# A change to a kernel

A Trainium2 kernel in raw Bass for eight cores. Each change is traced through the code before it is run; then its result is given, and at the end why.

## The inputs

From the reference program:

~~~python
kernel_name = 'mk_seq_postln_d1_jaxref_1024_643cee'
def setup_inputs(seed: int = 0):
    np.random.seed(seed)
    _w = jnp.asarray
    def _L0_attn_setup():
        import jax, jax.numpy as jnp
        import numpy as np
        import math
        NUM_HEADS = 8
        D_HEAD = 128
        DEPTH = 1
        LAMBDA_INIT = 0.8 - 0.6 * math.exp(-0.3 * DEPTH)
        EPS = 1e-05
        key = jax.random.key(seed)
        ks = jax.random.split(key, 10)
        B, N, D = (2, 2048, 1024)
        s = 0.02
        return {'X': jax.random.normal(ks[0], (B, N, D), jnp.float32), 'Wq': jax.random.normal(ks[1], (2 * D_HEAD * NUM_HEADS, D), jnp.float32) * s, 'Wk': jax.random.normal(ks[2], (2 * D_HEAD * NUM_HEADS, D), jnp.float32) * s, 'Wv': jax.random.normal(ks[3], (2 * D_HEAD * NUM_HEADS, D), jnp.float32) * s, 'Wo': jax.random.normal(ks[4], (D, 2 * D_HEAD * NUM_HEADS), jnp.float32) * s, 'lambda_q1': jax.random.normal(ks[5], (NUM_HEADS, D_HEAD), jnp.float32) * 0.1, 'lambda_k1': jax.random.normal(ks[6], (NUM_HEADS, D_HEAD), jnp.float32) * 0.1, 'lambda_q2': jax.random.normal(ks[7], (NUM_HEADS, D_HEAD), jnp.float32) * 0.1, 'lambda_k2': jax.random.normal(ks[8], (NUM_HEADS, D_HEAD), jnp.float32) * 0.1, 'rms_scale': jnp.ones((2 * D_HEAD,), jnp.float32)}
    _L0_attn_in = _L0_attn_setup()
    def _L0_ffn_setup():
        import jax, jax.numpy as jnp
        import numpy as np
        B, S, H = (2, 2048, 1024)
        E, K, F_EXP, F_SHARED = (16, 2, 512, 1024)
        key = jax.random.key(seed)
        ks = jax.random.split(key, 9)
        sc = 1.0 / np.sqrt(H)
        scf = 1.0 / np.sqrt(F_EXP)
        scfs = 1.0 / np.sqrt(F_SHARED)
        return {'x': jax.random.normal(ks[0], (B, S, H), dtype=jnp.float32), 'router_w': jax.random.normal(ks[1], (H, E), dtype=jnp.float32) * sc, 'gate_w': jax.random.normal(ks[2], (E, H, F_EXP), dtype=jnp.float32) * sc, 'up_w': jax.random.normal(ks[3], (E, H, F_EXP), dtype=jnp.float32) * sc, 'down_w': jax.random.normal(ks[4], (E, F_EXP, H), dtype=jnp.float32) * scf, 'shared_gate_w': jax.random.normal(ks[5], (H, F_SHARED), dtype=jnp.float32) * sc, 'shared_up_w': jax.random.normal(ks[6], (H, F_SHARED), dtype=jnp.float32) * sc, 'shared_down_w': jax.random.normal(ks[7], (F_SHARED, H), dtype=jnp.float32) * scfs}
    _L0_ffn_in = _L0_ffn_setup()
    _d = {
        "L0_attn_X": _L0_attn_in["X"],
        "L0_attn_Wq": _L0_attn_in["Wq"],
        "L0_attn_Wk": _L0_attn_in["Wk"],
        "L0_attn_Wv": _L0_attn_in["Wv"],
        "L0_attn_Wo": _L0_attn_in["Wo"],
        "L0_attn_lambda_q1": _L0_attn_in["lambda_q1"],
        "L0_attn_lambda_k1": _L0_attn_in["lambda_k1"],
        "L0_attn_lambda_q2": _L0_attn_in["lambda_q2"],
        "L0_attn_lambda_k2": _L0_attn_in["lambda_k2"],
        "L0_attn_rms_scale": _L0_attn_in["rms_scale"],
        "L0_ffn_router_w": _L0_ffn_in["router_w"],
        "L0_ffn_gate_w": _L0_ffn_in["gate_w"],
        "L0_ffn_up_w": _L0_ffn_in["up_w"],
        "L0_ffn_down_w": _L0_ffn_in["down_w"],
        "L0_ffn_shared_gate_w": _L0_ffn_in["shared_gate_w"],
        "L0_ffn_shared_up_w": _L0_ffn_in["shared_up_w"],
        "L0_ffn_shared_down_w": _L0_ffn_in["shared_down_w"],
    }
    _x0 = _d["L0_attn_X"]
    _d["L0_attn_X"] = jax.random.normal(jax.random.fold_in(jax.random.key(seed), 1), (8, 4096, 1024), dtype=_x0.dtype)
    del _x0
    return _d
~~~

## The kernel

This version passes the check below. Parts that the changes do not touch are left out, as marked.

~~~python
import math
import numpy as np
import concourse.bass as bass
import concourse.mybir as mybir
from concourse.bass_utils import run_bass_kernel_spmd
from contextlib import ExitStack
F32 = mybir.dt.float32
BF16 = mybir.dt.bfloat16
AF = mybir.ActivationFunctionType
ALU = mybir.AluOpType
AX = mybir.AxisListType
T = 4096
D = 1024
H = 8
DV = 256
NE = 16
FE = 512
FS = 1024
SCALE = 1.0 / math.sqrt(128.0)
LAMBDA_INIT = 0.8 - 0.6 * math.exp(-0.3)
EPS = 1e-5
NU = H * 32
fIDENT, fONES, fRMSB, fLAM, fBIG = 0, 128, 256, 512, 640
bIDENT, bONES, bSEL = 0, 128, 256
bBIG = bSEL + 2048
# ... lines 26 to 29 left out
bQ = bBIG
bK = [bBIG + 8192, bBIG + 16384]
bV = [bBIG + 24576, bBIG + 32768]
bE1 = [bBIG + 40960, bBIG + 45056, bBIG + 49152]
bE2 = [bBIG + 53248, bBIG + 57344]
bPT = bBIG + 61440
bOST = bPT + 4096
bOTM = bOST + 1024
fD1 = [fBIG + 1024, fBIG + 1040]
fD2 = [fBIG + 1028, fBIG + 1044]
fDEN = [fBIG + 1056, fBIG + 1056 + 16]
fON = [fBIG + 1100, fBIG + 1100 + 256]
fSQ = fBIG + 1100 + 512
bWO = bBIG
bOB = [bWO + 16384, bWO + 24576]
# ... lines 45 to 56 left out
bCT = bG + 512
bRW = bCT + 1024
bCF = bRW + 128
# ... lines 60 to 68 left out
SEMS = (
    "ld_const", "ld_constg", "ones_set", "su_pe", "su_dve", "su_act",
    "ld_xt", "ld_wq", "ld_wk", "ld_wv", "pj_mm", "pj_ev", "pj_out",
    "ld_q", "ld_k", "ld_v", "s_mm", "exps", "dve_self", "act_self", "dens", "c1_done", "comb",
    "tr_mm", "tr_ev", "pv_mm", "epi", "t2_done", "rinv", "otm", "otr", "ose", "ot_out0", "ot_out1",
# ... lines 74 to 82 left out
def build_program():
    nc = bass.Bass("TRN2", target_bir_lowering=False)
    dt = nc.dram_tensor
    E = {}
# ... lines 87 to 93 left out
        E[n] = dt(n, s, F32, kind="ExternalInput").ap()
    E["self"] = dt("self", [NE, NE * 128], F32, kind="ExternalInput").ap()
    E["YT"] = dt("YT", [D, T], F32, kind="ExternalOutput").ap()
    for n, s, d in (("QTh", [2048, T], BF16), ("KTh", [2048, T], BF16), ("VH", [T, 2048], BF16),
                    ("OT", [2048, T], BF16), ("X1F", [D, T], F32), ("X1B", [D, T], BF16)):
        E[n] = dt(n, s, d, kind="Internal").ap()
    with ExitStack() as ctx:
        c = Ctx()
        c.E = E
        c.AB = ctx.enter_context(nc.sbuf_tensor("AB", [128, 73728], BF16))
        c.AF = ctx.enter_context(nc.sbuf_tensor("AFr", [128, 15488], F32))
        c.S1p = ctx.enter_context(nc.psum_tensor("S1p", [128, 1024], F32))
        c.S2p = ctx.enter_context(nc.psum_tensor("S2p", [128, 1024], F32))
        c.trp = [ctx.enter_context(nc.psum_tensor("trp0", [128, 1024], BF16)),
                 ctx.enter_context(nc.psum_tensor("trp1", [128, 1024], BF16))]
        c.ovp = ctx.enter_context(nc.psum_tensor("ovp", [128, 512], F32))
        c.pob = ctx.enter_context(nc.psum_tensor("pob", [128, 1024], BF16))
        S = Ctx()
        S.ld_const, S.ld_constg, S.ones_set, S.su_pe, S.su_dve, S.su_act = [
            ctx.enter_context(nc.semaphore(n)) for n in SEMS[:6]]
        s = {n: ctx.enter_context(nc.semaphore(n)) for n in SEMS[6:]}
        s.update(ld_const=S.ld_const, ld_constg=S.ld_constg, ones_set=S.ones_set,
                 su_pe=S.su_pe, su_dve=S.su_dve, su_act=S.su_act)
        with nc.Block() as block:
            @block.tensor
            def _(e):
                tensor_setup(e, c, s)
                tensor_proj(e, c, s)
                tensor_attn(e, c, s)
                tensor_wo(e, c, s)
                tensor_ffn(e, c, s)
            @block.scalar
            def _(e):
                scalar_setup(e, c, s)
                scalar_proj(e, c, s)
                scalar_attn(e, c, s)
                scalar_wo(e, c, s)
                scalar_ffn(e, c, s)
            @block.vector
            def _(e):
                vector_setup(e, c, s)
                vector_attn(e, c, s)
                vector_wo(e, c, s)
                vector_ffn(e, c, s)
            @block.gpsimd
            def _(e):
                gpsimd_all(e, c, s)
            @block.sync
            def _(e):
                sync_all(e, c, s)
    return nc
def views(c):
    def ab(off, n, p0=0, np_=128):
        return c.AB[p0:p0 + np_, off:off + n]
    def af(off, n, p0=0, np_=128):
        return c.AF[p0:p0 + np_, off:off + n]
    return ab, af
# ... lines 151 to 153 left out
def tensor_setup(e, c, s):
    ab, af = views(c)
    e.wait_ge(s["ld_const"], 16 * 7)
    e.matmul(c.ovp[:, 0:256], af(fONES, 128, 0, 1), af(fSM, DV, 0, 1), start=True, stop=True).then_inc(s["su_pe"], 1)
    e.wait_ge(s["su_dve"], 7)
    e.transpose(c.ovp[0:1, 256:264], af(fLs + 5, 1, 0, 8), af(fIDENT, 8, 0, 8)).then_inc(s["su_pe"], 1)
    e.wait_ge(s["su_dve"], 8)
    e.matmul(c.ovp[:, 264:272], af(fONES, 128, 0, 1), af(fLs + 6, 8, 0, 1), start=True, stop=True).then_inc(s["su_pe"], 1)
def vector_setup(e, c, s):
    ab, af = views(c)
# ... lines 164 to 180 left out
def scalar_setup(e, c, s):
    ab, af = views(c)
    e.wait_ge(s["su_dve"], 5)
    e.activation(af(fLs + 2, 2, 0, 8), af(fLs, 2, 0, 8), AF.Exp).then_inc(s["su_act"], 1)
def tensor_proj(e, c, s):
    ab, af = views(c)
# ... lines 187 to 207 left out
def scalar_proj(e, c, s):
    ab, af = views(c)
    for g in range(384):
        b = 512 * (g % 2)
        if g < 256:
            row, col, src = g // 8, g % 8, c.S1p
        else:
            row, col, src = 32 + (g - 256) // 4, g % 4, c.S2p
        if col == 0 and row >= 1:
            e.wait_ge(s["pj_out"], 16 * row)
        e.wait_ge(s["pj_mm"], g + 1)
        e.copy(ab(bSTG + 512 * col, 512), src[:, b:b + 512]).then_inc(s["pj_ev"], 1)
def tensor_span(e, c, s, u, j):
    ab, af = views(c)
    h, qt = u // 32, u % 32
    if j == 0 and qt == 0:
        e.wait_ge(s["ld_q"], 16 * (h + 1))
        e.wait_ge(s["ld_k"], 16 * (h + 1))
        e.wait_ge(s["ld_v"], 16 * (h + 1))
    for br in range(2):
        Sp = (c.S1p, c.S2p)[br]
        freed = 8 * u + 2 * j + br - 1
        if freed >= 1:
            e.wait_ge(s["exps"], freed)
        for half in range(2):
            mm = e.matmul(Sp[:, 512 * half:512 * half + 512],
                          ab(bQ + 4096 * br + 128 * qt, 128),
                          ab(bK[h % 2] + 4096 * br + 1024 * j + 512 * half, 512), start=True, stop=True)
        mm.then_inc(s["s_mm"], 1)
def tensor_tr(e, c, s, u, ktg):
    ab, af = views(c)
    if ktg == 0:
        e.wait_ge(s["comb"], u + 1)
    n = 4 * u + ktg
    if n >= 2:
        e.wait_ge(s["tr_ev"], n - 1)
    for i in range(8):
        mm = e.transpose(c.trp[ktg % 2][:, 128 * i:128 * i + 128],
                         ab(bE1[u % 3] + 1024 * ktg + 128 * i, 128), ab(bIDENT, 128))
    mm.then_inc(s["tr_mm"], 1)
def tensor_pv(e, c, s, u, half):
    ab, af = views(c)
    h, sl = u // 32, u % 2
    if half == 0 and u >= 1:
        e.wait_ge(s["epi"], u)
    for kt in range(16 * half, 16 * half + 16):
        if kt % 8 == 0:
            e.wait_ge(s["tr_ev"], 4 * u + kt // 8 + 1)
        mm = e.matmul(c.ovp[:, 256 * sl:256 * sl + 256], ab(bPT + 128 * kt, 128),
                      ab(bV[h % 2] + 256 * kt, 256), start=(kt == 0), stop=(kt == 31))
    if half == 1:
        mm.then_inc(s["pv_mm"], 1)
def tensor_attn(e, c, s):
    ab, af = views(c)
    e.wait_ge(s["su_dve"], 9)
    e.wait_ge(s["ld_constg"], 32)
    e.wait_ge(s["pj_ev"], 384)
    for u in range(NU + 4):
        cur, prv = u < NU, 2 <= u <= NU + 1
        if cur:
            tensor_span(e, c, s, u, 0)
        if u >= 4:
            o = u - 4
            e.wait_ge(s["otm"], o + 1)
            if o % 4 == 0 and o >= 4:
                e.wait_ge(s["ose"], o // 2)
            for ch in range(2):
                mm = e.transpose(c.pob[:, 256 * (o % 4) + 128 * ch:256 * (o % 4) + 128 * ch + 128],
                                 ab(bOTM + 256 * (o % 2) + 128 * ch, 128), ab(bIDENT, 128))
            mm.then_inc(s["otr"], 1)
        if prv:
            tensor_tr(e, c, s, u - 2, 0)
        if cur:
            tensor_span(e, c, s, u, 1)
        if prv:
            tensor_tr(e, c, s, u - 2, 1)
            tensor_tr(e, c, s, u - 2, 2)
        if cur:
            tensor_span(e, c, s, u, 2)
        if prv:
            tensor_tr(e, c, s, u - 2, 3)
            tensor_pv(e, c, s, u - 2, 0)
        if cur:
            tensor_span(e, c, s, u, 3)
        if prv:
            tensor_pv(e, c, s, u - 2, 1)
def scalar_attn(e, c, s):
    ab, af = views(c)
    for u in range(NU + 2):
        if u < NU:
            for j in range(4):
                for br in range(2):
                    e.wait_ge(s["s_mm"], 8 * u + 2 * j + br + 1)
                    if j == 0 and br == 0:
                        if u >= 3:
                            e.wait_ge(s["tr_mm"], 4 * (u - 2))
                        if u >= 2:
                            e.wait_ge(s["dens"], u - 1)
                    if j == 0 and br == 1 and u >= 2:
                        e.wait_ge(s["comb"], u - 1)
                    dst = bE1[u % 3] if br == 0 else bE2[u % 2]
                    den = (fD1, fD2)[br][u % 2] + j
                    e.activation(ab(dst + 1024 * j, 1024), (c.S1p, c.S2p)[br][:, :], AF.Exp, scale=SCALE,
                                 accum_out=af(den, 1)).then_inc(s["exps"], 1)
        if u >= 2:
            o = u - 2
            fo = fDEN[o % 2]
            e.wait_ge(s["t2_done"], o + 1)
            e.activation(af(fo + 8, 1), af(fo + 7, 1), AF.Ln).then_inc(s["act_self"], 1)
            e.wait_ge(s["act_self"], o + 1)
            e.activation(af(fo + 9, 1), af(fo + 8, 1), AF.Exp, scale=-0.5).then_inc(s["rinv"], 1)
def vector_dens(e, c, s, u):
    ab, af = views(c)
    h, sl = u // 32, u % 2
    fo = fDEN[sl]
    base = 5 * u
    e.wait_ge(s["exps"], 8 * u + 8)
    e.tensor_reduce(af(fo, 2), c.AF[:, fD1[sl]:fD1[sl] + 8].rearrange("p (b x) -> p b x", b=2),
                    AX.X, ALU.add).then_inc(s["dve_self"], 1)
    n = vector_self_at(u, 0)
    e.wait_ge(s["dve_self"], n + 1)
    e.reciprocal(af(fo + 4, 2), af(fo, 2)).then_inc(s["dve_self"], 1)
    e.wait_ge(s["dve_self"], n + 2)
    e.tensor_tensor(af(fo + 3, 1), af(fo, 1), af(fo + 5, 1), ALU.mult).then_inc(s["dve_self"], 1)
    e.wait_ge(s["dve_self"], n + 3)
    e.tensor_tensor(af(fo + 6, 1), af(fo + 3, 1), af(fLAM + h, 1), ALU.mult).then_inc(s["dens"], 1)
    e.wait_ge(s["dens"], u + 1)
    e.tensor_scalar(ab(bE2[sl], 4096), ab(bE2[sl], 4096), af(fo + 6, 1), None, ALU.mult).then_inc(s["c1_done"], 1)
def vector_self_at(u, part):
    if part == 0:
        return 3 * u + 2 * max(0, u - 1)
    return 3 * min(NU, u + 2) + 2 * u
def vector_epi(e, c, s, u):
    ab, af = views(c)
    sl = u % 2
    fo, fd = fON[sl], fDEN[sl]
    n = vector_self_at(u, 1)
    e.wait_ge(s["dens"], u + 1)
    e.wait_ge(s["pv_mm"], u + 1)
    e.tensor_scalar(af(fo, 256), c.ovp[:, 256 * sl:256 * sl + 256], af(fd + 4, 1), None, ALU.mult).then_inc(s["epi"], 1)
    e.wait_ge(s["epi"], u + 1)
    e.tensor_tensor(af(fSQ, 256), af(fo, 256), af(fo, 256), ALU.mult).then_inc(s["dve_self"], 1)
    e.wait_ge(s["dve_self"], n + 1)
    e.tensor_scalar(af(fSQ, 256), af(fSQ, 256), 1.0 / DV, EPS, ALU.mult, ALU.add,
                    accum_out=af(fd + 7, 1)).then_inc(s["t2_done"], 1)
    e.wait_ge(s["rinv"], u + 1)
    e.tensor_scalar(af(fo, 256), af(fo, 256), af(fd + 9, 1), None, ALU.mult).then_inc(s["dve_self"], 1)
    e.wait_ge(s["dve_self"], n + 2)
    if u >= 2:
        e.wait_ge(s["otr"], u - 1)
    e.tensor_tensor(ab(bOTM + 256 * sl, 256), af(fo, 256), af(fRMSB, 256), ALU.mult).then_inc(s["otm"], 1)
def vector_trev(e, c, s, u, ktg):
    ab, af = views(c)
    e.wait_ge(s["tr_mm"], 4 * u + ktg + 1)
    if ktg == 0 and u >= 1:
        e.wait_ge(s["pv_mm"], u)
    e.tensor_copy(ab(bPT + 1024 * ktg, 1024), c.trp[ktg % 2][:, :]).then_inc(s["tr_ev"], 1)
def vector_attn(e, c, s):
    ab, af = views(c)
    e.wait_ge(s["su_dve"], 9)
    for u in range(NU + 4):
        prv = 2 <= u <= NU + 1
        if u >= 4 and u % 4 == 3:
            grp = (u - 7) // 4
            e.wait_ge(s["otr"], u - 3)
            for ch in range(2):
                if grp >= 1:
                    e.wait_ge(s["ot_out%d" % ch], 16 * grp)
                e.tensor_copy(c.AB[:, bOST + 512 * ch:bOST + 512 * ch + 512].rearrange("p (q x) -> p q x", q=4),
                              c.pob[:, :].rearrange("p (q x) -> p q x", q=4)[:, :, 128 * ch:128 * ch + 128]
                              ).then_inc(s["ose"], 1)
        if prv:
            for ktg in range(3):
                vector_trev(e, c, s, u - 2, ktg)
        if 1 <= u <= NU:
            vector_dens(e, c, s, u - 1)
        if prv:
            vector_trev(e, c, s, u - 2, 3)
            vector_epi(e, c, s, u - 2)
def tensor_wo(e, c, s):
    ab, af = views(c)
    for n in range(8):
        for m in range(8):
            g = 8 * n + m
            if m == 0:
                e.wait_ge(s["ld_ob%d" % (n % 2)], 16 * (n // 2 + 1))
                if n == 0:
                    e.wait_ge(s["ld_wo"], 16)
            if g >= 2:
                e.wait_ge(s["wo_rev"], g - 1)
            for ec in range(16):
                mm = e.matmul(c.S1p[:, 512 * (m % 2):512 * (m % 2) + 512], ab(bWO + 1024 * ec + 128 * m, 128),
                              ab(bOB[n % 2] + 512 * ec, 512), start=(ec == 0), stop=(ec == 15))
            mm.then_inc(s["wo_mm"], 1)
        if n >= 1:
            e.wait_ge(s["stat"], 3 * n)
        else:
            e.wait_ge(s["ones_set"], 1)
        for k in range(8):
            e.wait_ge(s["r_bf"], 8 * n + k + 1)
            e.matmul(c.S2p[:, 0:512], ab(bONES, 128), ab(bRB + 512 * k, 512), start=(k == 0), stop=(k == 7))
            e.wait_ge(s["r_sq"], 8 * n + k + 1)
            mm = e.matmul(c.S2p[:, 512:1024], ab(bONES, 128), ab(bRSQ + 512 * k, 512), start=(k == 0), stop=(k == 7))
        mm.then_inc(s["st_mm"], 1)
def vector_stats(e, c, s, ps, ft, n, st_mm, stat, var):
    ab, af = views(c)
    e.wait_ge(s[st_mm], n + 1)
    e.tensor_scalar(af(ft, 512), ps[:, 0:512], 1.0 / D, None, ALU.mult).then_inc(s[stat], 1)
    e.tensor_scalar(af(ft + 512, 512), ps[:, 512:1024], 1.0 / D, EPS, ALU.mult, ALU.add).then_inc(s[stat], 1)
    e.wait_ge(s[stat], 3 * n + 2)
    e.tensor_tensor(af(ft + 1024, 512), af(ft, 512), af(ft, 512), ALU.mult).then_inc(s[stat], 1)
    e.wait_ge(s[stat], 3 * n + 3)
    e.tensor_tensor(af(ft + 1024, 512), af(ft + 512, 512), af(ft + 1024, 512), ALU.subtract).then_inc(s[var], 1)
def scalar_rstd(e, c, s, ft, n, var, done):
    ab, af = views(c)
    e.wait_ge(s[var], n + 1)
    e.activation(af(ft + 512, 512), af(ft + 1024, 512), AF.Ln).then_inc(s[done], 1)
    e.wait_ge(s[done], 2 * n + 1)
    e.activation(af(ft + 1024, 512), af(ft + 512, 512), AF.Exp, scale=-0.5).then_inc(s[done], 1)
def vector_wo(e, c, s):
    ab, af = views(c)
# ... lines 429 to 446 left out
    ab, af = views(c)
# ... lines 448 to 460 left out
def tensor_ffn(e, c, s):
    ab, af = views(c)
    for Q in range(4):
# ... lines 464 to 481 left out
        for j in range(8):
            e.wait_ge(s["rt_cfb"], 8 * Q + j + 1)
            if j >= 1:
                e.wait_ge(s["rt_ct"], 8 * Q + j)
            e.transpose(c.trp[0][0:16, 0:128], ab(bCF, 16), ab(bIDENT, 128)).then_inc(s["rt_tr"], 1)
        e.wait_ge(s["ld_sg"], 16 * (Q + 1))
# ... lines 488 to 515 left out
        for ei in range(NE):
            X = 16 * Q + ei
# ... lines 518 to 567 left out
def scalar_ffn(e, c, s):
    ab, af = views(c)
    for Q in range(4):
        for j in range(8):
            J = 8 * Q + j
# ... lines 573 to 579 left out
        for g in range(144):
            G = 144 * Q + g
# ... lines 582 to 597 left out
def vector_ffn(e, c, s):
    ab, af = views(c)
    for Q in range(4):
# ... lines 601 to 605 left out
        for j in range(8):
            J = 8 * Q + j
# ... lines 608 to 626 left out
            e.wait_ge(r, 11 * J + 8)
            e.reduce_max(af(fPRB + 4, 1), af(fPRB + 64, 16), AX.X).then_inc(r, 1)
            e.wait_ge(r, 11 * J + 9)
            e.tensor_scalar(af(fPRB + 48, 16), af(fPRB + 32, 16), af(fPRB + 4, 1), None, ALU.is_ge).then_inc(r, 1)
            e.wait_ge(r, 11 * J + 10)
            e.tensor_tensor(af(fCFT, 16), af(fPRB + 32, 16), af(fPRB + 48, 16), ALU.mult).then_inc(s["rt_cf"], 1)
            e.wait_ge(s["rt_tr"], J + 1)
            e.tensor_copy(ab(bCT + 128 * j, 128, 0, NE), c.trp[0][0:16, 0:128]).then_inc(s["rt_ct"], 1)
            e.wait_ge(s["rt_cfb"], J + 1)
# ... lines 636 to 647 left out
        for ei in range(NE):
            X = 16 * Q + ei
# ... lines 650 to 685 left out
def gpsimd_all(e, c, s):
    ab, af = views(c)
    E = c.E
# ... lines 689 to 694 left out
    e.dma_start(out=ab(bW2, 16384), in_=E["WkT"]).then_inc(s["ld_wk"], 16)
    e.wait_ge(s["pj_mm"], 128)
    e.dma_start(out=ab(bW, 16384), in_=E["WvT"]).then_inc(s["ld_wv"], 16)
    for u in range(NU):
        e.wait_ge(s["c1_done"], u + 1)
        e.wait_ge(s["exps"], 8 * u + 8)
        e.tensor_tensor(ab(bE1[u % 3], 4096), ab(bE1[u % 3], 4096), ab(bE2[u % 2], 4096),
                        ALU.add).then_inc(s["comb"], 1)
    e.wait_ge(s["pv_mm"], NU)
    e.dma_start(out=ab(bWO, 16384), in_=E["WoT"]).then_inc(s["ld_wo"], 16)
    e.wait_ge(s["st_mm"], 8)
# ... lines 706 to 725 left out
def sync_load_k(e, c, s, h):
    kt_r = c.E["KTh"].rearrange("(c p) t -> p c t", p=128)
    vh_r = c.E["VH"].rearrange("(t p) o -> p t o", p=128)
    e.dma_start(out=c.AB[:, bK[h % 2]:bK[h % 2] + 8192].rearrange("p (c t) -> p c t", c=2),
                in_=kt_r[:, 2 * h:2 * h + 2, :]).then_inc(s["ld_k"], 16)
    e.dma_start(out=c.AB[:, bV[h % 2]:bV[h % 2] + 8192].rearrange("p (t o) -> p t o", t=32),
                in_=vh_r[:, :, 256 * h:256 * h + 256]).then_inc(s["ld_v"], 16)
def sync_load_q(e, c, s, h):
    qt_r = c.E["QTh"].rearrange("(c p) t -> p c t", p=128)
    e.dma_start(out=c.AB[:, bQ:bQ + 8192].rearrange("p (c t) -> p c t", c=2),
                in_=qt_r[:, 2 * h:2 * h + 2, :]).then_inc(s["ld_q"], 16)
def sync_all(e, c, s):
    ab, af = views(c)
    E = c.E
# ... lines 740 to 744 left out
    vh_r = E["VH"].rearrange("(t p) o -> p t o", p=128)
    for row in range(64):
        if row < 32:
            e.wait_ge(s["pj_ev"], 8 * (row + 1))
            dst = (E["QTh"], E["KTh"])[row // 16][(row % 16) * 128:(row % 16 + 1) * 128, :]
            e.dma_start(out=dst, in_=ab(bSTG, 4096)).then_inc(s["pj_out"], 16)
        else:
            e.wait_ge(s["pj_ev"], 256 + 4 * (row - 31))
            e.dma_start(out=vh_r[:, row - 32, :], in_=ab(bSTG, 2048)).then_inc(s["pj_out"], 16)
    e.wait_ge(s["pj_mm"], 384)
    e.wait_ge(s["pj_out"], 16 * 64)
    sync_load_q(e, c, s, 0)
    sync_load_k(e, c, s, 0)
    for u in range(NU + 4):
        h, qt = u // 32, u % 32
        if u < NU and qt == 0 and h >= 1:
            e.wait_ge(s["s_mm"], 8 * u)
            sync_load_q(e, c, s, h)
        if u < NU and qt == 2 and h + 1 < H:
            e.wait_ge(s["s_mm"], 8 * 32 * h + 1)
            if h >= 1:
                e.wait_ge(s["pv_mm"], 32 * h)
            sync_load_k(e, c, s, h + 1)
        if u >= 4 and u % 4 == 3:
            o = u - 4
            h, grp = o // 32, (o % 32) // 4
            for ch in range(2):
                e.wait_ge(s["ose"], 2 * (o // 4) + ch + 1)
                e.dma_start(out=E["OT"][h * 256 + ch * 128:h * 256 + ch * 128 + 128, grp * 512:grp * 512 + 512],
                            in_=ab(bOST + 512 * ch, 512)).then_inc(s["ot_out%d" % ch], 16)
    ot_r = E["OT"].rearrange("(c p) t -> p c t", p=128)
# ... lines 776 to 779 left out
    e.wait_ge(s["ot_out0"], 16 * 64)
    e.wait_ge(s["ot_out1"], 16 * 64)
    e.wait_ge(s["pv_mm"], NU)
    e.wait_ge(s["otm"], NU)
    for n in range(8):
        if n >= 2:
            e.wait_ge(s["wo_mm"], 8 * (n - 1))
        e.dma_start(out=c.AB[:, bOB[n % 2]:bOB[n % 2] + 8192].rearrange("p (c t) -> p c t", c=16),
                    in_=ot_r[:, :, 512 * n:512 * n + 512]).then_inc(s["ld_ob%d" % (n % 2)], 16)
# ... lines 789 to 815 left out
def sync_x1(e, c, s, n, x1f_r, x1b_r):
    e.wait_ge(s["x1c"], 16 * (n + 1))
    e.dma_start(out=x1f_r[:, :, 512 * n:512 * n + 512],
                in_=c.AF[:, fX1:fX1 + 4096].rearrange("p (c t) -> p c t", c=8)).then_inc(s["x1f_out"], 16)
    e.wait_ge(s["x1b"], 8 * (n + 1))
    e.dma_start(out=x1b_r[:, :, 512 * n:512 * n + 512],
                in_=c.AB[:, bX1B:bX1B + 4096].rearrange("p (c t) -> p c t", c=8)).then_inc(s["x1b_out"], 16)
def make_sel():
    s = np.zeros((NE, NE * 128), dtype=np.float32)
    for e in range(NE):
        s[e, e * 128:(e + 1) * 128] = 1.0
    return s
def swz(m):
    m = np.asarray(m, dtype=np.float32)
    c = m.shape[0] // 128
    return np.ascontiguousarray(m.reshape(c, 128, m.shape[1]).transpose(1, 0, 2).reshape(128, -1))
# ... lines 832 to 855 left out
def kernel(**inputs):
    nc = build_program()
    in_maps = [make_inputs_for_core(inputs, b) for b in range(8)]
    res = run_bass_kernel_spmd(nc, in_maps, core_ids=list(range(8)))
    out = np.stack([np.asarray(r["YT"]).T for r in res.results], axis=0)
    return np.ascontiguousarray(out).astype(np.float32)
~~~

## The check

Each version is built for the chip and then run in the instruction-level simulator with its race detector on. The run must end, and the outputs must be finite and agree with the reference within bounds. A version can fail by a data race, a semaphore race, a deadlock, NaN or inf, wrong values, a read of memory that it has not written, or a refusal by the build. The simulator fills memory that was never written with NaN and refuses most reads of bytes that still belong to an earlier tile. The race detector takes semaphore waits and drains, with what follows from them, as order. Queue order serves between TensorE's matmuls and transposes, except in the row-tile case below; on another engine it does not order a compute instruction's write after an earlier compute instruction's read, whatever the distance. It also counts as data races, when nothing orders them, two engines on one PSUM bank and 32-partition quadrant, reads included; two matmuls from different row tiles of one tiling mode into one bank and quadrant; and two Pool instructions in which different Q7 cores both read or both write the same 16 partitions, the cores being counted from each operand's start partition. A wait on an engine's compute instruction covers its earlier compute instructions. Most reads of SBUF or PSUM bytes last written under another tensor's name are refused, padding included.

## Change 1, to the kernel above

~~~diff
--- before.py
+++ after.py
@@ -21,25 +21,29 @@
 EPS = 1e-5
 NU = H * 32
 fIDENT, fONES, fRMSB, fLAM, fBIG = 0, 128, 256, 512, 640
+FB = 73728
 bIDENT, bONES, bSEL = 0, 128, 256
 bBIG = bSEL + 2048
 bXTB = bBIG
 bW = bXTB + 32768
 bW2 = bW + 16384
 bSTG = bW2 + 16384
+SPANS = ((0, 1536), (1536, 1536), (3072, 1024))
+PVS = ((0, 6), (6, 12), (12, 18), (18, 24), (24, 28), (28, 32))
 bQ = bBIG
 bK = [bBIG + 8192, bBIG + 16384]
 bV = [bBIG + 24576, bBIG + 32768]
-bE1 = [bBIG + 40960, bBIG + 45056, bBIG + 49152]
-bE2 = [bBIG + 53248, bBIG + 57344]
-bPT = bBIG + 61440
-bOST = bPT + 4096
-bOTM = bOST + 1024
-fD1 = [fBIG + 1024, fBIG + 1040]
-fD2 = [fBIG + 1028, fBIG + 1044]
-fDEN = [fBIG + 1056, fBIG + 1056 + 16]
-fON = [fBIG + 1100, fBIG + 1100 + 256]
-fSQ = fBIG + 1100 + 512
+bE1 = [bBIG + 40960 + 4096 * i for i in range(4)]
+bOST = [bBIG + 57344, bBIG + 57344 + 1024]
+fD = [fBIG + 1024 + 8 * i for i in range(2)]
+fDEN = [fBIG + 1048 + 8 * i for i in range(8)]
+fMS = [fBIG + 1112, fBIG + 1116]
+fLN = fBIG + 1120
+fRS = [fBIG + 1124, fBIG + 1128]
+fON = [fBIG + 1136 + 256 * i for i in range(8)]
+fSQ = fBIG + 1136 + 2048
+bE2 = [FB + 2 * (fSQ + 256) + 4096 * i for i in range(2)]
+bPT = [FB + 2 * (fSQ + 256) + 8192 + 4096 * i for i in range(3)]
 bWO = bBIG
 bOB = [bWO + 16384, bWO + 24576]
 bRB = bWO + 32768
@@ -69,8 +73,8 @@
 SEMS = (
     "ld_const", "ld_constg", "ones_set", "su_pe", "su_dve", "su_act",
     "ld_xt", "ld_wq", "ld_wk", "ld_wv", "pj_mm", "pj_ev", "pj_out",
-    "ld_q", "ld_k", "ld_v", "s_mm", "exps", "dve_self", "act_self", "dens", "c1_done", "comb",
-    "tr_mm", "tr_ev", "pv_mm", "epi", "t2_done", "rinv", "otm", "otr", "ose", "ot_out0", "ot_out1",
+    "ld_q0", "ld_q1", "ld_q2", "ld_q3", "ld_k", "ld_v", "s_mm", "exps", "den_sum", "den_inv", "den_rat", "dens",
+    "c1_done", "comb", "pt0", "pt1", "pt2", "pv_mm", "epi", "sq_done", "ms_done", "ln_done", "rinv", "otm", "ot_out0", "ot_out1",
     "ld_wo", "ld_ob0", "ld_ob1", "ld_xr", "wo_mm", "wo_rev", "r_bf", "r_sq", "st_mm", "stat", "var_done",
     "rstd", "x1c", "x1b", "x1f_out", "x1b_out",
     "ld_rw", "ld_xb", "lg_mm", "lg_ev", "lgt_mm", "lgt_ev", "rt_neg", "rt_exp", "rt_cf", "rt_cfb", "rt_tr", "rt_ct",
@@ -95,19 +99,20 @@
     E["self"] = dt("self", [NE, NE * 128], F32, kind="ExternalInput").ap()
     E["YT"] = dt("YT", [D, T], F32, kind="ExternalOutput").ap()
     for n, s, d in (("QTh", [2048, T], BF16), ("KTh", [2048, T], BF16), ("VH", [T, 2048], BF16),
-                    ("OT", [2048, T], BF16), ("X1F", [D, T], F32), ("X1B", [D, T], BF16)):
+                    ("OTK", [T, 2048], BF16), ("X1F", [D, T], F32), ("X1B", [D, T], BF16)):
         E[n] = dt(n, s, d, kind="Internal").ap()
     with ExitStack() as ctx:
         c = Ctx()
         c.E = E
-        c.AB = ctx.enter_context(nc.sbuf_tensor("AB", [128, 73728], BF16))
-        c.AF = ctx.enter_context(nc.sbuf_tensor("AFr", [128, 15488], F32))
-        c.S1p = ctx.enter_context(nc.psum_tensor("S1p", [128, 1024], F32))
-        c.S2p = ctx.enter_context(nc.psum_tensor("S2p", [128, 1024], F32))
-        c.trp = [ctx.enter_context(nc.psum_tensor("trp0", [128, 1024], BF16)),
-                 ctx.enter_context(nc.psum_tensor("trp1", [128, 1024], BF16))]
-        c.ovp = ctx.enter_context(nc.psum_tensor("ovp", [128, 512], F32))
-        c.pob = ctx.enter_context(nc.psum_tensor("pob", [128, 1024], BF16))
+        c.AB = ctx.enter_context(nc.sbuf_tensor("AB", [128, 104704], BF16))
+        c.AF = c.AB[:, FB:104704].bitcast(F32)
+        c.PS = ctx.enter_context(nc.psum_tensor("PS", [128, 4096], F32))
+        c.S1p = c.PS[:, 0:1024]
+        c.S2p = c.PS[:, 1024:2048]
+        c.trp = c.PS[:, 2048:2560].bitcast(BF16)
+        c.ovp = c.PS[:, 3072:3584]
+        c.SP = [c.PS[:, 0:1536], c.PS[:, 1536:3072]]
+        c.OV = [c.PS[:, 3072:3584], c.PS[:, 3584:4096]]
         S = Ctx()
         S.ld_const, S.ld_constg, S.ones_set, S.su_pe, S.su_dve, S.su_act = [
             ctx.enter_context(nc.semaphore(n)) for n in SEMS[:6]]
@@ -217,173 +222,145 @@
             e.wait_ge(s["pj_out"], 16 * row)
         e.wait_ge(s["pj_mm"], g + 1)
         e.copy(ab(bSTG + 512 * col, 512), src[:, b:b + 512]).then_inc(s["pj_ev"], 1)
-def tensor_span(e, c, s, u, j):
-    ab, af = views(c)
-    h, qt = u // 32, u % 32
-    if j == 0 and qt == 0:
-        e.wait_ge(s["ld_q"], 16 * (h + 1))
-        e.wait_ge(s["ld_k"], 16 * (h + 1))
-        e.wait_ge(s["ld_v"], 16 * (h + 1))
-    for br in range(2):
-        Sp = (c.S1p, c.S2p)[br]
-        freed = 8 * u + 2 * j + br - 1
-        if freed >= 1:
-            e.wait_ge(s["exps"], freed)
-        for half in range(2):
-            mm = e.matmul(Sp[:, 512 * half:512 * half + 512],
-                          ab(bQ + 4096 * br + 128 * qt, 128),
-                          ab(bK[h % 2] + 4096 * br + 1024 * j + 512 * half, 512), start=True, stop=True)
-        mm.then_inc(s["s_mm"], 1)
-def tensor_tr(e, c, s, u, ktg):
-    ab, af = views(c)
-    if ktg == 0:
+def tensor_attn(e, c, s):
+    ab, af = views(c)
+    e.wait_ge(s["su_dve"], 9)
+    e.wait_ge(s["pj_ev"], 384)
+    for u in range(NU + 3):
+        h, qt, v = u // 32, u % 32, u - 3
+        for i in range(6):
+            if u < NU:
+                if i == 0 and qt == 0:
+                    e.wait_ge(s["ld_k"], 16 * (h + 1))
+                    e.wait_ge(s["ld_v"], 16 * (h + 1))
+                if i == 0 and qt % 8 == 0:
+                    e.wait_ge(s["ld_q%d" % (qt // 8)], 16 * (h + 1))
+                if 6 * u + i >= 2:
+                    e.wait_ge(s["exps"], 6 * u + i - 1)
+                k0, kn = SPANS[i // 2]
+                br = i % 2
+                for b in range(kn // 512):
+                    mm = e.matmul(c.SP[br][:, 512 * b:512 * b + 512], ab(bQ + 4096 * br + 128 * qt, 128),
+                                  ab(bK[h % 2] + 4096 * br + k0 + 512 * b, 512), start=True, stop=True)
+                mm.then_inc(s["s_mm"], 1)
+            if v >= 0:
+                if i == 0:
+                    e.wait_ge(s["pt%d" % (v % 3)], 16 * (v // 3 + 1))
+                    if v >= 2:
+                        e.wait_ge(s["epi"], v - 1)
+                for kt in range(*PVS[i]):
+                    mm = e.matmul(c.OV[v % 2][:, 0:256], ab(bPT[v % 3] + 128 * kt, 128),
+                                  ab(bV[(v // 32) % 2] + 256 * kt, 256), start=(kt == 0), stop=(kt == 31))
+                if i == 5:
+                    mm.then_inc(s["pv_mm"], 1)
+def scalar_attn(e, c, s):
+    ab, af = views(c)
+    for u in range(NU + 5):
+        for i in range(6):
+            if u < NU:
+                br, j = i % 2, i // 2
+                k0, kn = SPANS[j]
+                e.wait_ge(s["s_mm"], 6 * u + i + 1)
+                if i == 0 and u >= 2:
+                    e.wait_ge(s["den_sum"], u - 1)
+                if i == 1 and u >= 2:
+                    e.wait_ge(s["comb"], u - 1)
+                dst = (bE1[u % 4], bE2[u % 2])[br]
+                e.activation(ab(dst + k0, kn), c.SP[br][:, 0:kn], AF.Exp, scale=SCALE,
+                             accum_out=af(fD[u % 2] + 3 * br + j, 1)).then_inc(s["exps"], 1)
+            g = (u - 5) // 4
+            if i == 1 and u >= 5 and (u - 5) % 4 == 3:
+                e.wait_ge(s["ms_done"], g + 1)
+                e.activation(af(fLN, 4), af(fMS[g % 2], 4), AF.Ln).then_inc(s["ln_done"], 1)
+                e.wait_ge(s["ln_done"], g + 1)
+                e.activation(af(fRS[g % 2], 4), af(fLN, 4), AF.Exp, scale=-0.5).then_inc(s["rinv"], 1)
+def vector_comb(e, c, s, u):
+    ab, af = views(c)
+    d = fDEN[u % 8]
+    e.wait_ge(s["exps"], 6 * u + 6)
+    e.tensor_reduce(af(d, 2), c.AF[:, fD[u % 2]:fD[u % 2] + 6].rearrange("p (b x) -> p b x", b=2),
+                    AX.X, ALU.add).then_inc(s["den_sum"], 1)
+    e.wait_ge(s["den_sum"], u + 1)
+    e.reciprocal(af(d + 2, 2), af(d, 2)).then_inc(s["den_inv"], 1)
+    e.wait_ge(s["den_inv"], u + 1)
+    e.tensor_tensor(af(d + 4, 1), af(d, 1), af(d + 3, 1), ALU.mult).then_inc(s["den_rat"], 1)
+    e.wait_ge(s["den_rat"], u + 1)
+    e.tensor_tensor(af(d + 5, 1), af(d + 4, 1), af(fLAM + u // 32, 1), ALU.mult).then_inc(s["dens"], 1)
+    e.wait_ge(s["dens"], u + 1)
+    e.tensor_scalar(ab(bE2[u % 2], 4096), ab(bE2[u % 2], 4096), af(d + 5, 1), None, ALU.mult).then_inc(s["c1_done"], 1)
+    e.wait_ge(s["c1_done"], u + 1)
+    e.tensor_tensor(ab(bE1[u % 4], 4096), ab(bE1[u % 4], 4096), ab(bE2[u % 2], 4096), ALU.add).then_inc(s["comb"], 1)
+def vector_tail(e, c, s, v):
+    ab, af = views(c)
+    g = v // 4
+    e.wait_ge(s["pv_mm"], v + 1)
+    e.tensor_scalar(af(fON[v % 8], 256), c.OV[v % 2][:, 0:256], af(fDEN[v % 8] + 2, 1), None,
+                    ALU.mult).then_inc(s["epi"], 1)
+    e.wait_ge(s["epi"], v + 1)
+    e.scalar_tensor_tensor(af(fSQ, 256), af(fON[v % 8], 256), 1.0 / DV, af(fON[v % 8], 256), ALU.mult, ALU.mult,
+                           accum_out=af(fMS[g % 2] + v % 4, 1)).then_inc(s["sq_done"], 1)
+    if v % 4 == 3:
+        e.wait_ge(s["sq_done"], v + 1)
+        e.tensor_scalar(af(fMS[g % 2], 4), af(fMS[g % 2], 4), EPS, None, ALU.add).then_inc(s["ms_done"], 1)
+def vector_attn(e, c, s):
+    ab, af = views(c)
+    e.wait_ge(s["su_dve"], 9)
+    for u in range(NU + 5):
+        if 1 <= u <= NU:
+            vector_comb(e, c, s, u - 1)
+        if 4 <= u <= NU + 3:
+            vector_tail(e, c, s, u - 4)
+        if u >= 5 and (u - 5) % 4 == 3:
+            g = (u - 5) // 4
+            e.wait_ge(s["rinv"], g + 1)
+            if g >= 2:
+                e.wait_ge(s["ot_out%d" % (g % 2)], 16 * (g // 2))
+            for i in range(4):
+                e.scalar_tensor_tensor(ab(bOST[g % 2] + 256 * i, 256), af(fON[4 * (g % 2) + i], 256),
+                                       af(fRS[g % 2] + i, 1), af(fRMSB, 256), ALU.mult, ALU.mult
+                                       ).then_inc(s["otm"], 1)
+def sync_attn(e, c, s):
+    ab, af = views(c)
+    for u in range(NU):
         e.wait_ge(s["comb"], u + 1)
-    n = 4 * u + ktg
-    if n >= 2:
-        e.wait_ge(s["tr_ev"], n - 1)
-    for i in range(8):
-        mm = e.transpose(c.trp[ktg % 2][:, 128 * i:128 * i + 128],
-                         ab(bE1[u % 3] + 1024 * ktg + 128 * i, 128), ab(bIDENT, 128))
-    mm.then_inc(s["tr_mm"], 1)
-def tensor_pv(e, c, s, u, half):
-    ab, af = views(c)
-    h, sl = u // 32, u % 2
-    if half == 0 and u >= 1:
-        e.wait_ge(s["epi"], u)
-    for kt in range(16 * half, 16 * half + 16):
-        if kt % 8 == 0:
-            e.wait_ge(s["tr_ev"], 4 * u + kt // 8 + 1)
-        mm = e.matmul(c.ovp[:, 256 * sl:256 * sl + 256], ab(bPT + 128 * kt, 128),
-                      ab(bV[h % 2] + 256 * kt, 256), start=(kt == 0), stop=(kt == 31))
-    if half == 1:
-        mm.then_inc(s["pv_mm"], 1)
-def tensor_attn(e, c, s):
-    ab, af = views(c)
-    e.wait_ge(s["su_dve"], 9)
-    e.wait_ge(s["ld_constg"], 32)
-    e.wait_ge(s["pj_ev"], 384)
-    for u in range(NU + 4):
-        cur, prv = u < NU, 2 <= u <= NU + 1
-        if cur:
-            tensor_span(e, c, s, u, 0)
-        if u >= 4:
-            o = u - 4
-            e.wait_ge(s["otm"], o + 1)
-            if o % 4 == 0 and o >= 4:
-                e.wait_ge(s["ose"], o // 2)
-            for ch in range(2):
-                mm = e.transpose(c.pob[:, 256 * (o % 4) + 128 * ch:256 * (o % 4) + 128 * ch + 128],
-                                 ab(bOTM + 256 * (o % 2) + 128 * ch, 128), ab(bIDENT, 128))
-            mm.then_inc(s["otr"], 1)
-        if prv:
-            tensor_tr(e, c, s, u - 2, 0)
-        if cur:
-            tensor_span(e, c, s, u, 1)
-        if prv:
-            tensor_tr(e, c, s, u - 2, 1)
-            tensor_tr(e, c, s, u - 2, 2)
-        if cur:
-            tensor_span(e, c, s, u, 2)
-        if prv:
-            tensor_tr(e, c, s, u - 2, 3)
-            tensor_pv(e, c, s, u - 2, 0)
-        if cur:
-            tensor_span(e, c, s, u, 3)
-        if prv:
-            tensor_pv(e, c, s, u - 2, 1)
-def scalar_attn(e, c, s):
-    ab, af = views(c)
-    for u in range(NU + 2):
-        if u < NU:
-            for j in range(4):
-                for br in range(2):
-                    e.wait_ge(s["s_mm"], 8 * u + 2 * j + br + 1)
-                    if j == 0 and br == 0:
-                        if u >= 3:
-                            e.wait_ge(s["tr_mm"], 4 * (u - 2))
-                        if u >= 2:
-                            e.wait_ge(s["dens"], u - 1)
-                    if j == 0 and br == 1 and u >= 2:
-                        e.wait_ge(s["comb"], u - 1)
-                    dst = bE1[u % 3] if br == 0 else bE2[u % 2]
-                    den = (fD1, fD2)[br][u % 2] + j
-                    e.activation(ab(dst + 1024 * j, 1024), (c.S1p, c.S2p)[br][:, :], AF.Exp, scale=SCALE,
-                                 accum_out=af(den, 1)).then_inc(s["exps"], 1)
-        if u >= 2:
-            o = u - 2
-            fo = fDEN[o % 2]
-            e.wait_ge(s["t2_done"], o + 1)
-            e.activation(af(fo + 8, 1), af(fo + 7, 1), AF.Ln).then_inc(s["act_self"], 1)
-            e.wait_ge(s["act_self"], o + 1)
-            e.activation(af(fo + 9, 1), af(fo + 8, 1), AF.Exp, scale=-0.5).then_inc(s["rinv"], 1)
-def vector_dens(e, c, s, u):
-    ab, af = views(c)
-    h, sl = u // 32, u % 2
-    fo = fDEN[sl]
-    base = 5 * u
-    e.wait_ge(s["exps"], 8 * u + 8)
-    e.tensor_reduce(af(fo, 2), c.AF[:, fD1[sl]:fD1[sl] + 8].rearrange("p (b x) -> p b x", b=2),
-                    AX.X, ALU.add).then_inc(s["dve_self"], 1)
-    n = vector_self_at(u, 0)
-    e.wait_ge(s["dve_self"], n + 1)
-    e.reciprocal(af(fo + 4, 2), af(fo, 2)).then_inc(s["dve_self"], 1)
-    e.wait_ge(s["dve_self"], n + 2)
-    e.tensor_tensor(af(fo + 3, 1), af(fo, 1), af(fo + 5, 1), ALU.mult).then_inc(s["dve_self"], 1)
-    e.wait_ge(s["dve_self"], n + 3)
-    e.tensor_tensor(af(fo + 6, 1), af(fo + 3, 1), af(fLAM + h, 1), ALU.mult).then_inc(s["dens"], 1)
-    e.wait_ge(s["dens"], u + 1)
-    e.tensor_scalar(ab(bE2[sl], 4096), ab(bE2[sl], 4096), af(fo + 6, 1), None, ALU.mult).then_inc(s["c1_done"], 1)
-def vector_self_at(u, part):
-    if part == 0:
-        return 3 * u + 2 * max(0, u - 1)
-    return 3 * min(NU, u + 2) + 2 * u
-def vector_epi(e, c, s, u):
-    ab, af = views(c)
-    sl = u % 2
-    fo, fd = fON[sl], fDEN[sl]
-    n = vector_self_at(u, 1)
-    e.wait_ge(s["dens"], u + 1)
-    e.wait_ge(s["pv_mm"], u + 1)
-    e.tensor_scalar(af(fo, 256), c.ovp[:, 256 * sl:256 * sl + 256], af(fd + 4, 1), None, ALU.mult).then_inc(s["epi"], 1)
-    e.wait_ge(s["epi"], u + 1)
-    e.tensor_tensor(af(fSQ, 256), af(fo, 256), af(fo, 256), ALU.mult).then_inc(s["dve_self"], 1)
-    e.wait_ge(s["dve_self"], n + 1)
-    e.tensor_scalar(af(fSQ, 256), af(fSQ, 256), 1.0 / DV, EPS, ALU.mult, ALU.add,
-                    accum_out=af(fd + 7, 1)).then_inc(s["t2_done"], 1)
-    e.wait_ge(s["rinv"], u + 1)
-    e.tensor_scalar(af(fo, 256), af(fo, 256), af(fd + 9, 1), None, ALU.mult).then_inc(s["dve_self"], 1)
-    e.wait_ge(s["dve_self"], n + 2)
-    if u >= 2:
-        e.wait_ge(s["otr"], u - 1)
-    e.tensor_tensor(ab(bOTM + 256 * sl, 256), af(fo, 256), af(fRMSB, 256), ALU.mult).then_inc(s["otm"], 1)
-def vector_trev(e, c, s, u, ktg):
-    ab, af = views(c)
-    e.wait_ge(s["tr_mm"], 4 * u + ktg + 1)
-    if ktg == 0 and u >= 1:
-        e.wait_ge(s["pv_mm"], u)
-    e.tensor_copy(ab(bPT + 1024 * ktg, 1024), c.trp[ktg % 2][:, :]).then_inc(s["tr_ev"], 1)
-def vector_attn(e, c, s):
-    ab, af = views(c)
-    e.wait_ge(s["su_dve"], 9)
-    for u in range(NU + 4):
-        prv = 2 <= u <= NU + 1
-        if u >= 4 and u % 4 == 3:
-            grp = (u - 7) // 4
-            e.wait_ge(s["otr"], u - 3)
-            for ch in range(2):
-                if grp >= 1:
-                    e.wait_ge(s["ot_out%d" % ch], 16 * grp)
-                e.tensor_copy(c.AB[:, bOST + 512 * ch:bOST + 512 * ch + 512].rearrange("p (q x) -> p q x", q=4),
-                              c.pob[:, :].rearrange("p (q x) -> p q x", q=4)[:, :, 128 * ch:128 * ch + 128]
-                              ).then_inc(s["ose"], 1)
-        if prv:
-            for ktg in range(3):
-                vector_trev(e, c, s, u - 2, ktg)
-        if 1 <= u <= NU:
-            vector_dens(e, c, s, u - 1)
-        if prv:
-            vector_trev(e, c, s, u - 2, 3)
-            vector_epi(e, c, s, u - 2)
+        if u >= 3:
+            e.wait_ge(s["pv_mm"], u - 2)
+        e.dma_start_transpose(out=c.AB[:, bPT[u % 3]:bPT[u % 3] + 4096].rearrange("p (k q) -> p k q", k=32),
+                              in_=ab(bE1[u % 4], 4096)).then_inc(s["pt%d" % (u % 3)], 16)
+def gpsimd_load_q(e, c, s, h, cc):
+    qt_r = c.E["QTh"].rearrange("(c p) t -> p c t", p=128)
+    e.dma_start(out=c.AB[:, bQ:bQ + 8192].rearrange("p (c t) -> p c t", c=2)[:, :, 1024 * cc:1024 * cc + 1024],
+                in_=qt_r[:, 2 * h:2 * h + 2, 1024 * cc:1024 * cc + 1024]).then_inc(s["ld_q%d" % cc], 16)
+def gpsimd_load_kv(e, c, s, h):
+    kt_r = c.E["KTh"].rearrange("(c p) t -> p c t", p=128)
+    vh_r = c.E["VH"].rearrange("(t p) o -> p t o", p=128)
+    e.dma_start(out=c.AB[:, bK[h % 2]:bK[h % 2] + 8192].rearrange("p (c t) -> p c t", c=2),
+                in_=kt_r[:, 2 * h:2 * h + 2, :]).then_inc(s["ld_k"], 16)
+    e.dma_start(out=c.AB[:, bV[h % 2]:bV[h % 2] + 8192].rearrange("p (t o) -> p t o", t=32),
+                in_=vh_r[:, :, 256 * h:256 * h + 256]).then_inc(s["ld_v"], 16)
+def gpsimd_attn(e, c, s):
+    e.wait_ge(s["pj_mm"], 384)
+    e.wait_ge(s["pj_out"], 16 * 64)
+    for cc in range(4):
+        gpsimd_load_q(e, c, s, 0, cc)
+    gpsimd_load_kv(e, c, s, 0)
+    otk_r = c.E["OTK"].rearrange("(n p) o -> p n o", p=128)
+    for u in range(NU + 5):
+        h, qt = u // 32, u % 32
+        if u < NU and qt == 4 and h + 1 < H:
+            e.wait_ge(s["s_mm"], 6 * 32 * h + 1)
+            if h >= 1:
+                e.wait_ge(s["pv_mm"], 32 * h)
+            gpsimd_load_kv(e, c, s, h + 1)
+        if u < NU and qt % 8 == 7 and h + 1 < H:
+            e.wait_ge(s["s_mm"], 6 * (u + 1))
+            gpsimd_load_q(e, c, s, h + 1, qt // 8)
+        if u >= 5 and (u - 5) % 4 == 3:
+            g = (u - 5) // 4
+            e.wait_ge(s["otm"], 4 * (g + 1))
+            e.dma_start(out=otk_r[:, 4 * (g % 8):4 * (g % 8) + 4, 256 * (g // 8):256 * (g // 8) + 256],
+                        in_=c.AB[:, bOST[g % 2]:bOST[g % 2] + 1024].rearrange("p (n o) -> p n o", n=4)
+                        ).then_inc(s["ot_out%d" % (g % 2)], 16)
 def tensor_wo(e, c, s):
     ab, af = views(c)
     for n in range(8):
@@ -483,7 +460,7 @@
             e.wait_ge(s["rt_cfb"], 8 * Q + j + 1)
             if j >= 1:
                 e.wait_ge(s["rt_ct"], 8 * Q + j)
-            e.transpose(c.trp[0][0:16, 0:128], ab(bCF, 16), ab(bIDENT, 128)).then_inc(s["rt_tr"], 1)
+            e.transpose(c.trp[0:16, 0:128], ab(bCF, 16), ab(bIDENT, 128)).then_inc(s["rt_tr"], 1)
         e.wait_ge(s["ld_sg"], 16 * (Q + 1))
         if Q >= 1:
             e.wait_ge(s["stat2"], 3 * 2 * Q)
@@ -631,7 +608,7 @@
             e.wait_ge(r, 11 * J + 10)
             e.tensor_tensor(af(fCFT, 16), af(fPRB + 32, 16), af(fPRB + 48, 16), ALU.mult).then_inc(s["rt_cf"], 1)
             e.wait_ge(s["rt_tr"], J + 1)
-            e.tensor_copy(ab(bCT + 128 * j, 128, 0, NE), c.trp[0][0:16, 0:128]).then_inc(s["rt_ct"], 1)
+            e.tensor_copy(ab(bCT + 128 * j, 128, 0, NE), c.trp[0:16, 0:128]).then_inc(s["rt_ct"], 1)
             e.wait_ge(s["rt_cfb"], J + 1)
             e.nop().then_inc(r, 1)
         for g in range(16):
@@ -695,11 +672,7 @@
     e.dma_start(out=ab(bW2, 16384), in_=E["WkT"]).then_inc(s["ld_wk"], 16)
     e.wait_ge(s["pj_mm"], 128)
     e.dma_start(out=ab(bW, 16384), in_=E["WvT"]).then_inc(s["ld_wv"], 16)
-    for u in range(NU):
-        e.wait_ge(s["c1_done"], u + 1)
-        e.wait_ge(s["exps"], 8 * u + 8)
-        e.tensor_tensor(ab(bE1[u % 3], 4096), ab(bE1[u % 3], 4096), ab(bE2[u % 2], 4096),
-                        ALU.add).then_inc(s["comb"], 1)
+    gpsimd_attn(e, c, s)
     e.wait_ge(s["pv_mm"], NU)
     e.dma_start(out=ab(bWO, 16384), in_=E["WoT"]).then_inc(s["ld_wo"], 16)
     e.wait_ge(s["st_mm"], 8)
@@ -723,17 +696,6 @@
             e.dma_start(out=ab(wb, 4096), in_=E["gw"][ei]).then_inc(s["ld_eg%d" % i], 16)
             e.dma_start(out=ab(wb + 4096, 4096), in_=E["uw"][ei]).then_inc(s["ld_eu%d" % i], 16)
             e.dma_start(out=ab(wb + 8192, 4096), in_=E["dw"][ei]).then_inc(s["ld_ed%d" % i], 16)
-def sync_load_k(e, c, s, h):
-    kt_r = c.E["KTh"].rearrange("(c p) t -> p c t", p=128)
-    vh_r = c.E["VH"].rearrange("(t p) o -> p t o", p=128)
-    e.dma_start(out=c.AB[:, bK[h % 2]:bK[h % 2] + 8192].rearrange("p (c t) -> p c t", c=2),
-                in_=kt_r[:, 2 * h:2 * h + 2, :]).then_inc(s["ld_k"], 16)
-    e.dma_start(out=c.AB[:, bV[h % 2]:bV[h % 2] + 8192].rearrange("p (t o) -> p t o", t=32),
-                in_=vh_r[:, :, 256 * h:256 * h + 256]).then_inc(s["ld_v"], 16)
-def sync_load_q(e, c, s, h):
-    qt_r = c.E["QTh"].rearrange("(c p) t -> p c t", p=128)
-    e.dma_start(out=c.AB[:, bQ:bQ + 8192].rearrange("p (c t) -> p c t", c=2),
-                in_=qt_r[:, 2 * h:2 * h + 2, :]).then_inc(s["ld_q"], 16)
 def sync_all(e, c, s):
     ab, af = views(c)
     E = c.E
@@ -751,41 +713,20 @@
         else:
             e.wait_ge(s["pj_ev"], 256 + 4 * (row - 31))
             e.dma_start(out=vh_r[:, row - 32, :], in_=ab(bSTG, 2048)).then_inc(s["pj_out"], 16)
-    e.wait_ge(s["pj_mm"], 384)
-    e.wait_ge(s["pj_out"], 16 * 64)
-    sync_load_q(e, c, s, 0)
-    sync_load_k(e, c, s, 0)
-    for u in range(NU + 4):
-        h, qt = u // 32, u % 32
-        if u < NU and qt == 0 and h >= 1:
-            e.wait_ge(s["s_mm"], 8 * u)
-            sync_load_q(e, c, s, h)
-        if u < NU and qt == 2 and h + 1 < H:
-            e.wait_ge(s["s_mm"], 8 * 32 * h + 1)
-            if h >= 1:
-                e.wait_ge(s["pv_mm"], 32 * h)
-            sync_load_k(e, c, s, h + 1)
-        if u >= 4 and u % 4 == 3:
-            o = u - 4
-            h, grp = o // 32, (o % 32) // 4
-            for ch in range(2):
-                e.wait_ge(s["ose"], 2 * (o // 4) + ch + 1)
-                e.dma_start(out=E["OT"][h * 256 + ch * 128:h * 256 + ch * 128 + 128, grp * 512:grp * 512 + 512],
-                            in_=ab(bOST + 512 * ch, 512)).then_inc(s["ot_out%d" % ch], 16)
-    ot_r = E["OT"].rearrange("(c p) t -> p c t", p=128)
+    sync_attn(e, c, s)
     xt_r = E["XT"].rearrange("(c p) t -> p c t", p=128)
     x1f_r = E["X1F"].rearrange("(c p) t -> p c t", p=128)
     x1b_r = E["X1B"].rearrange("(c p) t -> p c t", p=128)
     y_r = E["YT"].rearrange("(c p) t -> p c t", p=128)
-    e.wait_ge(s["ot_out0"], 16 * 64)
-    e.wait_ge(s["ot_out1"], 16 * 64)
+    e.wait_ge(s["ot_out0"], 16 * 32)
+    e.wait_ge(s["ot_out1"], 16 * 32)
     e.wait_ge(s["pv_mm"], NU)
     e.wait_ge(s["otm"], NU)
     for n in range(8):
         if n >= 2:
             e.wait_ge(s["wo_mm"], 8 * (n - 1))
-        e.dma_start(out=c.AB[:, bOB[n % 2]:bOB[n % 2] + 8192].rearrange("p (c t) -> p c t", c=16),
-                    in_=ot_r[:, :, 512 * n:512 * n + 512]).then_inc(s["ld_ob%d" % (n % 2)], 16)
+        e.dma_start_transpose(out=c.AB[:, bOB[n % 2]:bOB[n % 2] + 8192].rearrange("p (c t) -> p c t", c=16),
+                              in_=E["OTK"][512 * n:512 * n + 512, :]).then_inc(s["ld_ob%d" % (n % 2)], 16)
         if n >= 1:
             e.wait_ge(s["wo_rev"], 8 * n)
         e.dma_start(out=c.AF[:, fXT:fXT + 4096].rearrange("p (c t) -> p c t", c=8),
~~~

### Trace

1. Hunks in order.
   - Constants: `FB`, `SPANS` and `PVS` are new. There are four `bE1` slots and two `bOST`. `bE2` and `bPT` move into the float region, where the fD/fDEN/fMS/fLN/fRS/fON/fSQ layout is new.
   - Semaphores: `ld_q0..3`, `den_*`, `pt0..2`, `sq_done`, `ms_done` and `ln_done` replace `tr_*`, `otr`, `ose` and the self counters.
   - Memory: one SBUF tensor AB with AF as a bitcast, one PSUM tensor PS with views, and DRAM OTK in place of OT.
   - Attention is rewritten on all engines. P is transposed by DMA on sync, the combine moves to vector, and loads and stores move to gpsimd.
   - tensor_attn loses `e.wait_ge(s["ld_constg"], 32)`.
   - FFN: `c.trp[0]` becomes `c.trp`. sync_all: the OT load becomes a DMA transpose of OTK.

2. Space. AB is 104704 × 2 = 209408 bytes; the old pair was 147456 + 61952 = 209408. With fBIG = 640, fSQ = 3824, bE2 starts at 73728 + 2·4080 = 81888, and bPT at 90080, 94176 and 98272. The end is 102368, below 104704. The float fields run 1024–1040, 1048–1112, 1112–1120, 1120–1124, 1124–1132, 1136–3184 and 3184–3440 past fBIG, all disjoint. Transpose destinations begin at byte 180160, a multiple of 32. All fits.

3. PSUM. SP[0] is banks 0–2, SP[1] 3–5, and OV banks 6 and 7. Later views are S1p 0–1, S2p 2–3, trp 4 and ovp 6. Is a span refilled while being read? Flat span n uses SP[n%2] and waits `exps` ≥ n−1, which includes exp n−2. At n=2 the value is 1; at the last, n=1535, it is 1534. Each matmul writes 512 columns, one bank. OV[v%2] waits `epi` ≥ v−1, covering the read of v−2. Setup reads of bank 6 precede `su_dve` ≥ 9. No bank conflict.

4. bE1 reuse. Scalar at u writes bE1[u%4] after only `s_mm` ≥ 6u+1 and `den_sum` ≥ u−1. Could the DMA transpose of u−4 still be reading? The tensor queue at iteration u−1 handles v=u−4 and executes `e.wait_ge(s["pt%d" % (v % 3)], 16 * (v // 3 + 1))` before span 0 of u. For u=4, v=0 waits pt0 ≥ 16, then span 24 increments `s_mm` to 25, the value scalar awaits. That wait orders it.

5. bE2 and fD. bE2[u%2] is rewritten at i=1 after `comb` ≥ u−1, the combine of u−2. fD is rewritten at i=0 after `den_sum` ≥ u−1. fD holds 3·br+j, six values, reduced as 2×3. Vector waits `exps` ≥ 6u+6 before the reduction. Each following vector instruction waits on its predecessor. These reads and writes are ordered.

6. bPT and pt semaphores. Sync at u waits `comb` ≥ u+1 and, from u=3, `pv_mm` ≥ u−2, so slot u%3 has been consumed by v=u−3. Tensor waited the former pt value before that pv, so two transposes never share an unconsumed semaphore. Out is [128,32,128] from [128,4096]: block k puts key p on the partition and query q along it, as `ab(bPT[v % 3] + 128 * kt, 128)` needs. All transposes come from the sync queue, so the Trainium skill's DMA rule about two transposing streams is not hit.

7. Loads. Q chunk cc for h+1 waits `s_mm` ≥ 6(u+1) at qt=8cc+7, the last use of those columns. K/V for h+1 at qt=4 wait `s_mm` ≥ 192h+1 and `pv_mm` ≥ 32h; the former also shows tensor has passed `ld_k` and `ld_v` ≥ 16(h+1). No two unconsumed loads share a count.

8. Tail. fMS[g%2] is rewritten from iteration 4g+4; vector awaited rinv g−1 at iteration 4g, so Ln g−2 has read it. fLN: scalar's wait on ms_done g+1 follows vector's wait on rinv g. fRS: ms_done g+1 comes after the otm instructions of g−2. fON slots are eight deep, and the read of group g−2 at iteration 4g is covered by later vector waits before 4g+4. fDEN[v%8]+2 is read before the awaited epi. bOST waits `ot_out` 16·(g//2) from g=2; g ends at 63, giving 32 stores per semaphore, as `16 * 32` asks. Whether the new accum_out sums is not stated by the Trainium skill.

9. Deadlock? At u=8 vector waits rinv 1. Scalar needs ms_done 1, from v=3 at vector iteration 7, which needs pv_mm 4 from tensor iteration 6. Scalar's span at u=8 needs comb 7 (iteration 7) and tensor i=0 and 1, which need pt of v=5 and epi 4 (vector iteration 7). Nothing needs vector iteration 8. At u=260 ms_done is 64 from v=255 at 259. No cycle.

10. Output side. OTK rows are tokens and columns 256h+o. The transposed load [512,2048] → [128,16,512] gives column 128c+p on partition p, the old OT row. fXT and later float buffers now lie over bE2/bPT; sync waits pv_mm, otm and ot_out to their ends, so their last readers are done.

11. Removed waits. Old tensor_attn had `e.wait_ge(s["ld_constg"], 32)` before using bIDENT. Attention no longer uses bIDENT, but tensor_ffn still does: `e.transpose(c.trp[0:16, 0:128], ab(bCF, 16), ab(bIDENT, 128))`. Which printed line now orders that read after the load into bIDENT? tensor_setup waits `ld_const`, a different semaphore, and uses fIDENT. The new tensor_attn waits `su_dve`, `pj_ev`, `ld_k`, `ld_v`, `ld_q*`, `exps`, `pt*` and `epi`; none counts `ld_constg`. tensor_wo waits `ones_set` for bONES only. The FFN lines before the transpose wait `rt_cfb` and `rt_ct`.

12. Could a later DMA's completion stand in for it? The Trainium skill on DMA says that DMAs on one queue do not finish in order and that only the full semaphore increment shows landing. So waits on later gpsimd loads may not cover the constant load. The constant loads and parts of tensor_proj, vector_setup, gpsimd_all and tensor_ffn are left out; another wait on `ld_constg` could stand there, but no printed line shows one, and the diff adds none.

13. Weighing. The new slots, banks and counts close. The one opening is the dropped constant-load wait: bIDENT is read by TensorE with no printed wait on its loader, an access the race detector would count on any timing. An unseen wait would turn this into a pass. The forecast is a data race on the bf16 constants in the FFN phase, held with moderate confidence.

Verdict before the run: it fails with a data race (chance of passing: 46 in 100).

### Result

The version passed the check. It also gave the right result on a Trainium2 chip.

## Why change 1 passed

A near version failed with a data race:

~~~text
RaceCondition: Single-core race (core 0)
WRITE(AB) without proper synchronization with prior op READ(AB) which is DVE instruction #10, but this WRITE is only synchronized with DVE instructions through #9.
Prior Instruction I-43296 : DVE TensorReduce out=[dt.float32@AB_set+38552:[[52352, 128], [1, 2]]] in=[dt.float32@AB_set+38528:[[52352, 128], [3, 2], [1, 3]]] op=AluOpType.add axis=AxisListType.X  update:S[den_sum]++1
Current Instruction I-37238 : ACT Activation out=[dt.bfloat16@AB_set+51456:[[104704, 128], [1, 1536]], dt.float32@AB_set+38528:[[52352, 128], [1, 1]]] in=[dt.float32@PS_set:[[4096, 128], [1, 1536]], 0, 0.08838834764831843, 0] func=ActivationFunctionType.Exp  update:S[exps]++1
~~~

From that version to this one:

~~~diff
--- before.py
+++ after.py
@@ -262,4 +262,6 @@
                 k0, kn = SPANS[j]
                 e.wait_ge(s["s_mm"], 6 * u + i + 1)
+                if i == 0 and u >= 2:
+                    e.wait_ge(s["den_sum"], u - 1)
                 if i == 1 and u >= 2:
                     e.wait_ge(s["comb"], u - 1)
~~~

The place closest to breaking is the two-slot accumulator `fD`. At tile u the scalar engine's i = 0 Exp writes `af(fD[u % 2] + 3 * br + j, 1)`, which the vector reduce of u−2 reads.

`e.wait_ge(s["den_sum"], u - 1)` closes this: each reduce increments `den_sum` once, so u−1 means that reduce u−2 is done. The i = 1 wait on `comb` comes one Exp too late. The `s_mm` wait and the preceding tile's `comb` wait both reach back only to u−3.

The near version lacks exactly this wait, and its message names the pair. Float offset 38528 is 36864 + 640 + 1024, so `fD[0]`. The reduce writes 38552, which is `fDEN[0]` (u = 0). The Exp writes 1536 columns at 51456, which is `bE1[2]`. The first reported case is therefore u = 2, i = 0, with the reduce of u = 0, DVE instruction #10, uncovered.

The deciding rule is the check's: a write on another engine needs waits that cover the earlier read. The message confirms it. The version's own chip run was right; the near version's chip run is not shown.

The trace in hindsight. Step 5 closed the real risk: "fD is rewritten at i=0 after `den_sum` ≥ u−1". It gave no test of which other waits fall short.

The forecast went wrong in steps 11 to 13. From the removed `e.wait_ge(s["ld_constg"], 32)` they assumed that the FFN transpose's read of `bIDENT` had become unordered. The printed diff showed only that attention stopped reading `bIDENT`, so its local need for that wait ended. It printed no unordered pair for the FFN read. A missing wait among excerpts is not evidence of a race, and the verdict should have rested on the closed steps 2 to 10. The run reports no such race, so the passing version does not have this second fault as far as the detector sees. Among the printed lines, `tensor_attn`'s waits on later gpsimd loads, such as `ld_k` and `ld_v`, order the constant load.

Step 12's doubt establishes no fault here: by the Trainium skill's DMA page a GpSimd DMA posts its +1 on all 16 engines, each after that engine's earlier writes, so a later GpSimd load's full count does stand in for the constant load. A recount of the numbers in steps 2 to 9 finds no other false step.

To carry over. When an accumulator alternates between two slots across engines, check that a wait before its first rewrite covers the read from two tiles earlier. When a wait is removed with its local reader, do not forecast a race at a distant reader without an unordered pair shown in the code.
